# A change to a kernel

A Trainium2 kernel in Tile. Each change is traced through the code before it is run; then its result is given, and at the end why.

## The inputs

From the reference program:

~~~python
kernel_name = 'mk_cond_seq_d4_seqx_r4_36b2bd'
~~~

The reference program's inputs, by name, type and shape:

~~~text
x: float32 [64, 64, 256]
cond_256: float32 [64, 64]
L0_cond_norm_w: float32 [256, 64]
L0_cond_up_w: float32 [2048, 256]
L0_cond_down_w: float32 [256, 1024]
L1_cond_attn_gamma_w: float32 [256, 64]
L1_cond_attn_beta_w: float32 [256, 64]
L1_cond_W_q: float32 [256, 256]
L1_cond_W_k: float32 [256, 256]
L1_cond_W_v: float32 [256, 256]
L1_cond_W_o: float32 [256, 256]
L1_cond_attn_alpha_w: float32 [256, 64]
L1_cond_ffn_gamma_w: float32 [256, 64]
L1_cond_ffn_beta_w: float32 [256, 64]
L1_cond_gate_w: float32 [1024, 256]
L1_cond_hidden_w: float32 [1024, 256]
L1_cond_out_w: float32 [256, 1024]
L1_cond_out_b: float32 [256]
L1_cond_ffn_alpha_w: float32 [256, 64]
L2_cond_weight: float32 [256]
L2_cond_bias: float32 [256]
L2_cond_lin_w: float32 [256, 64]
L2_cond_lin_b: float32 [256]
L3_cond_Wd: float32 [128, 256]
L3_cond_bd: float32 [128]
L3_cond_Wu: float32 [256, 128]
L3_cond_bu: float32 [256]
L3_cond_Wdd: float32 [32768, 64]
L3_cond_bdd: float32 [32768]
L3_cond_Wdu: float32 [32768, 64]
L3_cond_bdu: float32 [32768]
~~~

## The kernel

This version passes the check below. Parts that the changes do not touch are left out, as marked.

~~~python
from contextlib import ExitStack
import concourse.bass as bass
import concourse.tile as tile
from concourse import mybir
from concourse.masks import make_identity
from concourse._compat import with_exitstack
F32 = mybir.dt.float32
F32R = mybir.dt.float32r
BF16 = mybir.dt.bfloat16
AF = mybir.ActivationFunctionType
ALU = mybir.AluOpType
AX = mybir.AxisListType
PSUM = bass.MemoryType.PSUM
DRAM = bass.MemoryType.DRAM
P = 128
NB = 64
L = 64
D = 256
NTOK = NB * L
T = 512
NBLK = NTOK // T
BB = T // L
TT = T // P
FF = 1024
# ... lines 25 to 33 stand in the diff
    i = 0
    for _ in main[0]:
        i += 1
        for k, (g, cnt) in enumerate(others):
            while done[k] < cnt * i // n:
                if next(g, None) is None:
                    done[k] = cnt
                    break
                done[k] += 1
    for g, _ in others:
        for _ in g:
            pass
@with_exitstack
def tile_kernel(ctx: ExitStack, tc, xT, x, condT, cw, upT, downT, qkvT, woT, ghT, outT_w,
                vecs, rows, g1, g2, out):
    nc = tc.nc
# ... lines 50 to 56 stand in the diff
        return ps[0].tile([P, 512], F32, tag=tag, bufs=bufs, name=f"{name}_{uid[0]}")
    x1d = dram.tile([NTOK, D], F32, name="x1d")
    x2d = dram.tile([NTOK, D], F32, name="x2d")
    alphad = dram.tile([2, NB, D], F32, name="alphad")
    s1d = dram.tile([2, NB, 128, BN], F32, name="s1d")
    s2d = dram.tile([2, NB, 64, D], F32, name="s2d")
    ident = const.tile([P, P], F32, name="ident")
    make_identity(nc, ident)
    nhalf = const.tile([P, TT], F32, name="nhalf")
    nc.gpsimd.memset(nhalf, -0.5)
    ones = const.tile([P, P], F32, name="ones")
    nc.gpsimd.memset(ones, 1.0)
    par = const.tile([P, 2], F32, name="par")
    part = const.tile([P, 1], mybir.dt.int32, name="part")
    nc.gpsimd.iota(part, pattern=[[0, 1]], base=0, channel_multiplier=1)
    pbit = const.tile([P, 1], mybir.dt.int32, name="pbit")
    nc.vector.tensor_scalar(pbit, part, 16, None, ALU.bitwise_and)
    pf = const.tile([P, 1], F32, name="pf")
    nc.vector.tensor_copy(pf, pbit)
    nc.vector.tensor_scalar(par[:, 1:2], pf, 1.0 / 16.0, None, ALU.mult)
    nc.vector.tensor_scalar(par[:, 0:1], pf, -1.0 / 16.0, 1.0, ALU.mult, ALU.add)
    ct = const.tile([64, NB], F32, name="ct")
    nc.sync.dma_start(out=ct, in_=condT)
    cwt = const.tile([64, 8, D], F32, name="cwt")
    nc.sync.dma_start(out=cwt, in_=cw)
    vc = const.tile([P, 7, 2], F32, name="vc")
    nc.scalar.dma_start(out=vc, in_=vecs)
    bo_tm = const.tile([P, D], F32, name="bo_tm")
    nc.scalar.dma_start(out=bo_tm, in_=rows[0:1, :].broadcast_to([P, D]))
    cv = const.tile([P, 8, 2, NB], F32, name="cv")
    for v in range(8):
        pb = bank("cv")
        for c in range(2):
            nc.tensor.matmul(pb[:, c * NB:(c + 1) * NB], lhsT=cwt[:, v, c * P:(c + 1) * P], rhs=ct,
                             start=True, stop=True)
        src = pb[:, 0:2 * NB].rearrange("p (c b) -> p c b", c=2)
        if v == V_NORM:
            nc.vector.tensor_scalar(cv[:, v], src, 1.0, None, ALU.add)
        elif v == V_LIN:
            th = const.tile([P, 2, NB], F32, name="th")
            for c in range(2):
                nc.scalar.activation(th[:, c], src[:, c], AF.Tanh, bias=vc[:, 3, c:c + 1])
                nc.vector.tensor_scalar(th[:, c], th[:, c], vc[:, 2, c:c + 1], vc[:, 1, c:c + 1],
                                        ALU.add, ALU.mult)
                nc.vector.tensor_scalar(cv[:, v, c], th[:, c], vc[:, 2, c:c + 1], None, ALU.add)
        else:
            nc.vector.tensor_copy(cv[:, v], src)
    w2 = const.tile([P, 2], F32, name="w2")
    nc.vector.tensor_tensor(w2, vc[:, 1, :], vc[:, 1, :], ALU.mult)
    for i, v in enumerate((V_AA, V_FA)):
        pb = bank("al")
        nc.tensor.matmul(pb[:NB, :D], lhsT=ct, rhs=cwt[:, v, :], start=True, stop=True)
        al = const.tile([NB, D], F32, name=f"al{i}")
        nc.vector.tensor_copy(al, pb[:NB, :D])
        nc.sync.dma_start(out=alphad[i], in_=al)
    gl = const.tile([66, NB], F32, name="gl")
    nc.scalar.mul(gl[0:64], ct, 0.1)
    nc.vector.memset(gl[64:66], 1.0)
    nc.vector.memset(gl[64:65], 0.1)
    stage = ctx.enter_context(tc.tile_pool(name="stage", bufs=2))
    def split_in(name, src, kc, n):
        hi = wts.tile([P, kc, n], F32R, name=f"{name}_hi")
        lo = wts.tile([P, kc, n], F32R, name=f"{name}_lo")
        step = 512 if n % 512 == 0 else 256
        v = src.rearrange("(c p) n -> p c n", p=P)
        for c in range(kc):
            for j in range(0, n, step):
                uid[0] += 1
                st = stage.tile([P, 512], F32, tag="st", name=f"st{uid[0]}")
                nc.sync.dma_start(out=st[:, :step], in_=v[:, c, j:j + step])
                nc.scalar.copy(hi[:, c, j:j + step], st[:, :step])
                nc.vector.tensor_tensor(lo[:, c, j:j + step], st[:, :step],
                                        hi[:, c, j:j + step].bitcast(F32), ALU.subtract)
        return hi, lo
    def mm3(out, l, r, first, last):
        nc.tensor.matmul(out, lhsT=l[0], rhs=r[0], start=first, stop=False)
        nc.tensor.matmul(out, lhsT=l[0], rhs=r[1], start=False, stop=False)
        nc.tensor.matmul(out, lhsT=l[1], rhs=r[0], start=False, stop=last)
    def rsqrt(pool, ss, scale, eps, name):
        ms = pool.tile([P, TT], F32, tag="ms", name=f"ms_{name}")
        nc.gpsimd.tensor_scalar(ms, ss, scale, eps, ALU.mult, ALU.add)
        rs = pool.tile([P, TT], F32, tag="rs", name=f"rs_{name}")
        nc.gpsimd.tensor_tensor(rs, ms, nhalf, ALU.pow)
        return rs
    def bc(v, c, b0):
        return cv[:, v, c, b0:b0 + BB].unsqueeze(2).broadcast_to([P, BB, L])
    def b3(ap):
        return ap.rearrange("p (b l) -> p b l", l=L)
    def gen_steps(pool):
        for which, (g, sd) in enumerate(((g1, s1d), (g2, s2d))):
            sflat = sd.rearrange("s b x y -> s b (x y)")
            W = 512
            for k in range(16384 // W):
                gt = pool.tile([66, 2, W], F32, tag="gt", bufs=2, name=f"gt{which}_{k}")
                nc.scalar.dma_start(out=gt, in_=g.rearrange("k (s r) -> k s r", s=2)[:, :, k * W:(k + 1) * W])
                stg = pool.tile([P, W], F32, tag="stg", bufs=2, name=f"stg{which}_{k}")
                for j in range(W // 512):
                    pb = bank("gen")
# ... lines 155 to 157 left out
                    if j % 2 == 0:
                        nc.scalar.copy(stg[:, j * 512:(j + 1) * 512], pb)
                    else:
                        nc.vector.tensor_copy(stg[:, j * 512:(j + 1) * 512], pb)
                    yield True
                for s in range(2):
                    nc.scalar.dma_start(out=sflat[s, :, k * W:(k + 1) * W], in_=stg[s * 64:(s + 1) * 64, :])
    def l0_steps(pool, up, wq, wm):
        blk, til = {}, {}
        def prep(i):
            t0, b0 = i * T, i * BB
            xf = pool.tile([P, 2, T], F32, tag="xf", bufs=1, name=f"xf{i}")
            nc.sync.dma_start(out=xf, in_=xT.rearrange("(c p) t -> p c t", p=P)[:, :, t0:t0 + T])
            xt = pool.tile([P, TT, D], F32, tag="xt", bufs=2, name=f"xt{i}")
            nc.sync.dma_start(out=xt, in_=x[t0:t0 + T, :].rearrange("(t p) d -> p t d", p=P))
            ss = pool.tile([P, TT], F32, tag="ss", bufs=2, name=f"ss{i}")
            for t in range(TT):
                junk = pool.tile([P, D], F32, tag="junk", bufs=1, name=f"junk{i}_{t}")
                nc.scalar.activation(junk, xt[:, t], AF.Square, accum_out=ss[:, t:t + 1])
            rs = rsqrt(pool, ss, 1.0 / D, 1e-6, f"l0_{i}")
            xh = pool.tile([P, 2, T], F32R, tag="xh", bufs=2, name=f"xh{i}")
            xl = pool.tile([P, 2, T], F32R, tag="xl", bufs=2, name=f"xl{i}")
            for c in range(2):
                xs = pool.tile([P, T], F32, tag="xs", bufs=2, name=f"xs{i}_{c}")
                nc.vector.tensor_tensor(b3(xs), b3(xf[:, c]), bc(V_NORM, c, b0), ALU.mult)
                nc.scalar.copy(xh[:, c], xs)
                nc.vector.tensor_tensor(xl[:, c], xs, xh[:, c].bitcast(F32), ALU.subtract)
            x1 = pool.tile([P, TT, D], F32, tag="x1", bufs=2, name=f"x1_{i}")
            blk[i] = (xt, rs, xh, xl, x1)
        def upper(g_, ch):
            i, t = divmod(g_, TT)
            xt, rs, xh, xl, x1 = blk[i]
            ts = slice(t * P, (t + 1) * P)
            if ch == 0:
                til[g_] = pool.tile([P, FF], F32, tag="h", bufs=2, name=f"h{g_}")
            h = til[g_]
            pg, pv = bank("pg"), bank("pv")
            for dst, off in ((pg, FF), (pv, 0)):
                o = off + ch * 512
                for c in range(2):
                    mm3(dst, (xh[:, c, ts], xl[:, c, ts]),
                        (up[0][:, c, o:o + 512], up[1][:, c, o:o + 512]), c == 0, c == 1)
            g = pool.tile([P, 512], F32, tag="g", bufs=2, name=f"g{g_}_{ch}")
            nc.scalar.activation(g, pg, AF.Gelu, scale=rs[:, t:t + 1])
            nc.vector.scalar_tensor_tensor(h[:, ch * 512:(ch + 1) * 512], pv, rs[:, t:t + 1], g,
                                           ALU.mult, ALU.mult)
        def quant(g_):
            h = til[g_]
            am = pool.tile([P, 4], F32, tag="am", bufs=4, name=f"am{g_}")
            nc.vector.tensor_reduce(am[:, 0:1], h, AX.X, ALU.max, apply_absolute_value=True)
            nc.vector.tensor_scalar(am[:, 1:2], am[:, 0:1], 1e-5, 1.0 / 127.0, ALU.max, ALU.mult)
            nc.vector.reciprocal(am[:, 2:3], am[:, 1:2])
            nc.vector.tensor_scalar(am[:, 3:4], am[:, 1:2], wm, None, ALU.mult)
            hm = pool.tile([P, FF], F32, tag="hm", bufs=1, name=f"hm{g_}")
            nc.vector.tensor_scalar(hm, h, am[:, 2:3], MAGIC, ALU.mult, ALU.add)
            q = pool.tile([P, FF], BF16, tag="q", bufs=2, name=f"q{g_}")
            nc.vector.tensor_scalar(q, hm, -MAGIC, 127.0, ALU.add, ALU.min)
            qt = pool.tile([P, 8, P], BF16, tag="qt", bufs=3, name=f"qt{g_}")
            nc.sync.dma_start_transpose(out=qt, in_=q)
            til[g_] = (am, qt)
        def lower(g_):
            i, t = divmod(g_, TT)
            xt, rs, xh, xl, x1 = blk[i]
            am, qt = til.pop(g_)
            py = bank("py")
            for f in range(8):
                nc.tensor.matmul(py[:, :D], lhsT=qt[:, f, :], rhs=wq[:, f, :], start=f == 0, stop=f == 7)
            nc.vector.scalar_tensor_tensor(x1[:, t], py[:, :D], am[:, 3:4], xt[:, t], ALU.mult, ALU.add)
            if t == TT - 1:
                t0 = i * T
                nc.sync.dma_start(out=x1d[t0:t0 + T, :].rearrange("(t p) d -> p t d", p=P), in_=x1)
                del blk[i]
        n = NBLK * TT
        prep(0)
        for g_ in range(n + 2):
            if g_ < n:
                upper(g_, 0)
                yield True
                upper(g_, 1)
                if g_ % TT == 1 and g_ // TT + 1 < NBLK:
                    prep(g_ // TT + 1)
                quant(g_)
# ... lines 240 to 246 stand in the diff
        up = split_in("up", upT, 2, 2 * FF)
        wts = keep
        wq = upw.tile([P, 8, D], BF16, name="wq")
        wd = [pool.tile([P, 4, D], F32, tag="h", bufs=2, name=f"wd{j}") for j in range(2)]
        sa = const.tile([P, 2], F32, name="sa")
        dv = downT.rearrange("(f p) d -> p f d", p=P)
        for j in range(2):
            nc.sync.dma_start(out=wd[j], in_=dv[:, 4 * j:4 * j + 4, :])
            wj = pool.tile([P, 4, D], F32, tag="hm", bufs=1, name=f"wj{j}")
            nc.scalar.activation(wj, wd[j], AF.Abs, accum_out=sa[:, j:j + 1])
        sb = const.tile([P, 4], F32, name="sb")
        nc.vector.tensor_tensor(sb[:, 0:1], sa[:, 0:1], sa[:, 1:2], ALU.add)
        pb = bank("wm")
        nc.tensor.matmul(pb[:, 0:1], lhsT=ones, rhs=sb[:, 0:1], start=True, stop=True)
        nc.vector.tensor_scalar(sb[:, 1:2], pb[:, 0:1], 1.0 / (FF * D), 1e-5, ALU.mult, ALU.max)
        nc.vector.reciprocal(sb[:, 2:3], sb[:, 1:2])
        wm = sb[:, 1:2]
        for j in range(2):
            wj = pool.tile([P, 4, D], F32, tag="hm", bufs=1, name=f"wk{j}")
            nc.vector.tensor_scalar(wj, wd[j], sb[:, 2:3], MAGIC, ALU.mult, ALU.add)
            nc.vector.tensor_scalar(wj, wj, -MAGIC, 1.0, ALU.add, ALU.min)
            nc.vector.tensor_scalar(wq[:, 4 * j:4 * j + 4, :], wj, -1.0, None, ALU.max)
        drive((l0_steps(pool, up, wq, wm), NBLK * TT * 2), (gen_steps(pool), 64))
    qkv = split_in("qkv", qkvT, 2, 3 * D)
# ... lines 271 to 278 stand in the diff
            nc.scalar.activation(junk, x1[:, t], AF.Square, accum_out=ss[:, t:t + 1])
        rs = rsqrt(pool, ss, 1.0 / D, 1e-6, f"{name}{i}")
        xn = pool.tile([P, TT, D], F32, tag="xn", bufs=1, name=f"xn{name}{i}")
        for t in range(TT):
# ... lines 283 to 443 stand in the diff
            for tp in range(TT // 2):
# ... lines 445 to 450 stand in the diff
                    nc.vector.bn_stats(st[:, t], x3[:, t])
                    nc.vector.bn_aggr(mv[:, t], st[:, t])
# ... lines 453 to 503 stand in the diff
           L1_cond_hidden_w, L1_cond_out_w, L1_cond_out_b, L1_cond_ffn_alpha_w, L2_cond_weight,
           L2_cond_bias, L2_cond_lin_w, L2_cond_lin_b, L3_cond_Wd, L3_cond_bd, L3_cond_Wu,
           L3_cond_bu, L3_cond_Wdd, L3_cond_bdd, L3_cond_Wdu, L3_cond_bdu):
    import numpy as np
    import concourse.bacc as bacc
    from concourse.bass_utils import run_bass_kernel_spmd
    def col(v):
        v = np.asarray(v)
        if v.shape[0] == P:
            return np.stack([v, v], axis=1)
        return v.reshape(2, P).T
    xa = np.asarray(x).reshape(NTOK, D)
    cws = [L0_cond_norm_w, L1_cond_attn_gamma_w, L1_cond_attn_beta_w, L1_cond_attn_alpha_w,
           L1_cond_ffn_gamma_w, L1_cond_ffn_beta_w, L1_cond_ffn_alpha_w, L2_cond_lin_w]
    wv = np.asarray(L1_cond_W_v).reshape(8, 2, 16, D).transpose(1, 0, 2, 3).reshape(D, D)
    qkvT = np.concatenate([np.asarray(L1_cond_W_q).T, np.asarray(L1_cond_W_k).T, wv.T], axis=1)
    ghT = np.concatenate([np.asarray(L1_cond_gate_w).T, np.asarray(L1_cond_hidden_w).T], axis=1)
    vecs = np.stack([col(v) for v in (L1_cond_out_b, L2_cond_weight, L2_cond_bias, L2_cond_lin_b,
                                      L3_cond_bu, L3_cond_bd, L3_cond_bu)], axis=1)
    def gmat(w, b, base, n0, n1):
        wt = np.asarray(w).reshape(n0, n1, 64).transpose(2, 1, 0).reshape(64, n0 * n1)
        bt = np.asarray(b).reshape(n0, n1).T.reshape(1, n0 * n1)
        return np.concatenate([wt, bt, np.asarray(base).T.reshape(1, n0 * n1)], axis=0)
    arrays = {
        "xT": xa.T, "x": xa, "condT": np.asarray(cond_256).T,
        "cw": np.stack([np.asarray(w).T for w in cws], axis=1),
        "upT": np.asarray(L0_cond_up_w).T, "downT": np.asarray(L0_cond_down_w).T,
        "qkvT": qkvT, "woT": np.asarray(L1_cond_W_o).T, "ghT": ghT,
        "outT_w": np.asarray(L1_cond_out_w).T, "vecs": vecs,
        "rows": np.asarray(L1_cond_out_b).reshape(1, D),
        "g1": gmat(L3_cond_Wdd, L3_cond_bdd, L3_cond_Wd, BN, D),
        "g2": gmat(L3_cond_Wdu, L3_cond_bdu, L3_cond_Wu, D, BN),
    }
    arrays = {k: np.ascontiguousarray(v) for k, v in arrays.items()}
    nc = bacc.Bacc("TRN2", target_bir_lowering=False, num_devices=1)
    args = {k: nc.dram_tensor(f"in_{k}", v.shape, mybir.dt.from_np(v.dtype), kind="ExternalInput").ap()
            for k, v in arrays.items()}
    args["out"] = nc.dram_tensor("out_y", (D, NTOK), F32, kind="ExternalOutput").ap()
    with tile.TileContext(nc) as tc:
        tile_kernel(tc, **args)
    r = run_bass_kernel_spmd(nc, [{f"in_{k}": v for k, v in arrays.items()}], core_ids=[0])
    got = r.results[0]["out_y"]
    return np.ascontiguousarray(np.asarray(got).T.reshape(NB, L, D))
~~~

## The check

Each version is built for the chip and then run in the instruction-level simulator with its race detector on. The run must end, and the outputs must be finite and agree with the reference within bounds. A version can fail by a data race, a semaphore race, a deadlock, NaN or inf, wrong values, a read of memory that it has not written, or a refusal by the build. The simulator fills memory that was never written with NaN and refuses most reads of bytes that still belong to an earlier tile. Tile gives a tile its slot at its first write; tiles of one tag take their slots in the order in which the code first writes them, while other ready work may be reordered; a deadlock over slots is found when the kernel is built. The race detector takes semaphore waits and drains, with what follows from them, as order. Queue order serves between TensorE's matmuls and transposes, except in the row-tile case below; on another engine it does not order a compute instruction's write after an earlier compute instruction's read, whatever the distance. It also counts as data races, when nothing orders them, two engines on one PSUM bank and 32-partition quadrant, reads included; two matmuls from different row tiles of one tiling mode into one bank and quadrant; and two Pool instructions in which different Q7 cores both read or both write the same 16 partitions, the cores being counted from each operand's start partition. A wait on an engine's compute instruction covers its earlier compute instructions. Most reads of SBUF or PSUM bytes last written under another tensor's name are refused, padding included.

## Change 1, to the kernel above

~~~diff
--- before.py
+++ after.py
@@ -25,9 +25,6 @@
 BN = 128
 MAGIC = 12582912.0
 V_NORM, V_AG, V_AB, V_AA, V_FG, V_FB, V_FA, V_LIN = range(8)
-def interleave(*gens):
-    runs = [list(g) for g in gens]
-    return runs
 def drive(main, *others):
     n = max(1, main[1])
     done = [0] * len(others)
@@ -50,7 +47,8 @@
     const = ctx.enter_context(tc.tile_pool(name="const", bufs=1))
     wts = ctx.enter_context(tc.tile_pool(name="wts", bufs=1))
     dram = ctx.enter_context(tc.tile_pool(name="dram", bufs=1, space=DRAM))
-    ps = [ctx.enter_context(tc.tile_pool(name="ps", bufs=8, space=PSUM))]
+    ph1 = ExitStack()
+    ps = [ph1.enter_context(tc.tile_pool(name="ps1", bufs=8, space=PSUM))]
     uid = [0]
     def bank(name="b", tag="bank", bufs=8):
         uid[0] += 1
@@ -240,7 +238,7 @@
             if g_ >= 2:
                 lower(g_ - 2)
             yield True
-    with ExitStack() as ph:
+    with ph1 as ph:
         pool = ph.enter_context(tc.tile_pool(name="p1", bufs=1))
         upw = ph.enter_context(tc.tile_pool(name="upw", bufs=1))
         keep, wts = wts, upw
@@ -271,8 +269,7 @@
     wo = split_in("wo", woT, 2, D)
     gh = split_in("gh", ghT, 2, 2 * FF)
     wout = split_in("wout", outT_w, 8, D)
-    def norm_fm(pool, x1, i, vg, vb, name):
-        b0 = i * BB
+    def norm_tm(pool, x1, i, name):
         ss = pool.tile([P, TT], F32, tag="ss", bufs=2, name=f"ss{name}{i}")
         for t in range(TT):
             junk = pool.tile([P, D], F32, tag="junk", bufs=1, name=f"junk{name}{i}_{t}")
@@ -283,161 +280,210 @@
             nc.vector.tensor_scalar(xn[:, t], x1[:, t], rs[:, t:t + 1], None, ALU.mult)
         xh = pool.tile([P, 2, T], F32R, tag="xh", bufs=2, name=f"xh{name}{i}")
         xl = pool.tile([P, 2, T], F32R, tag="xl", bufs=2, name=f"xl{name}{i}")
-        for c in range(2):
-            pt = bank("pt")
-            for t in range(TT):
-                nc.tensor.transpose(pt[:, t * P:(t + 1) * P], xn[:, t, c * P:(c + 1) * P], ident)
-            xg = pool.tile([P, T], F32, tag="xg", bufs=2, name=f"xg{name}{i}_{c}")
-            nc.vector.tensor_tensor(b3(xg), b3(pt), bc(vg, c, b0), ALU.mult)
-            nc.vector.tensor_tensor(b3(xg), b3(xg), bc(vb, c, b0), ALU.add)
-            nc.scalar.copy(xh[:, c], xg)
-            nc.vector.tensor_tensor(xl[:, c], xg, xh[:, c].bitcast(F32), ALU.subtract)
-        return xh, xl
+        return xn, xh, xl
+    def norm_fm(pool, xn, xh, xl, i, c, vg, vb, pt):
+        b0 = i * BB
+        for t in range(TT):
+            nc.tensor.transpose(pt[:, t * P:(t + 1) * P], xn[:, t, c * P:(c + 1) * P], ident)
+        uid[0] += 1
+        xg = pool.tile([P, T], F32, tag="xg", bufs=2, name=f"xg{uid[0]}")
+        nc.vector.tensor_tensor(b3(xg), b3(pt), bc(vg, c, b0), ALU.mult)
+        nc.vector.tensor_tensor(b3(xg), b3(xg), bc(vb, c, b0), ALU.add)
+        nc.scalar.copy(xh[:, c], xg)
+        nc.vector.tensor_tensor(xl[:, c], xg, xh[:, c].bitcast(F32), ALU.subtract)
     def load_alpha(pool, which, i):
-        at = pool.tile([P, TT, D], F32, tag="alpha", bufs=1, name=f"alpha{which}_{i}")
+        at = pool.tile([P, TT, D], F32, tag="alpha", bufs=2, name=f"alpha{which}_{i}")
         for h in range(2):
             src = alphad[which, i * BB:(i + 1) * BB, :].rearrange("(t h) d -> h t d", h=2)[h:h + 1]
             nc.scalar.dma_start(out=at[h * 64:(h + 1) * 64], in_=src.broadcast_to([64, TT, D]))
         return at
-    def attn_steps(pool, vxs):
-        for i in range(NBLK):
-            t0, b0 = i * T, i * BB
-            x1 = pool.tile([P, TT, D], F32, tag="x1", bufs=2, name=f"ax1_{i}")
-            nc.sync.dma_start(out=x1, in_=x1d[t0:t0 + T, :].rearrange("(t p) d -> p t d", p=P))
+    def load_block(pool, src, i):
+        xb = pool.tile([P, TT, D], F32, tag="x1", bufs=2, name=f"{src.name}_{i}")
+        nc.sync.dma_start(out=xb, in_=src[i * T:(i + 1) * T, :].rearrange("(t p) d -> p t d", p=P))
+        return xb
+    def attention(pool, vx):
+        blk, units = {}, {}
+        def start(i):
+            x1 = load_block(pool, x1d, i)
             at = load_alpha(pool, 0, i)
-            xh, xl = norm_fm(pool, x1, i, V_AG, V_AB, "a")
-            yield True
-            vx = vxs[0]
+            blk[i] = dict(x1=x1, at=at, n=norm_tm(pool, x1, i, "a"))
+        def norm(i, c):
+            xn, xh, xl = blk[i]["n"]
+            norm_fm(pool, xn, xh, xl, i, c, V_AG, V_AB, bank("pt", "mm", 3))
+        def val(i):
+            _, xh, xl = blk[i]["n"]
             for tp in range(TT // 2):
-                pv = bank("v")
+                pv = bank("v", "mm", 3)
                 for u in range(2):
                     t = 2 * tp + u
                     ts = slice(t * P, (t + 1) * P)
                     for c in range(2):
                         mm3(pv[:, u * D:(u + 1) * D], (xh[:, c, ts], xl[:, c, ts]),
                             (qkv[0][:, c, 2 * D:], qkv[1][:, c, 2 * D:]), c == 0, c == 1)
-                for u in range(2):
-                    t = 2 * tp + u
-                    for e in range(2):
-                        nc.scalar.copy(vx[:, t, e, :, e * 16:(e + 1) * 16],
-                                       pv[:, u * D + e * P:u * D + (e + 1) * P].rearrange("p (h d) -> p h d", d=16))
+                for e in range(2):
+                    nc.scalar.copy(
+                        vx[:, 2 * tp:2 * tp + 2, e, :, e * 16:(e + 1) * 16],
+                        pv.rearrange("p (u e h d) -> p u e h d", u=2, e=2, d=16)[:, :, e])
             vb = pool.tile([P, TT, 2, 8, 32], F32, tag="vb", bufs=2, name=f"vb{i}")
             for e in range(2):
                 for h in range(2):
                     nc.sync.dma_start(out=vb[e * 64:(e + 1) * 64, :, h], in_=vx[h * 64:(h + 1) * 64, :, e])
-            qf = pool.tile([P, 2, T], F32, tag="qf", bufs=1, name=f"qf{i}")
-            kb = pool.tile([P, 2, BB, 2, L], F32, tag="kb", bufs=2, name=f"kb{i}")
-            for m in range(2):
-                pq, pk = bank("q"), bank("k")
-                for dst, off in ((pq, 0), (pk, D)):
-                    o = slice(off + m * P, off + (m + 1) * P)
-                    for c in range(2):
-                        mm3(dst, (qkv[0][:, c, o], qkv[1][:, c, o]), (xh[:, c], xl[:, c]), c == 0, c == 1)
-                nc.vector.tensor_copy(qf[:, m], pq)
-                for e in range(2):
-                    nc.scalar.activation(kb[:, m, :, e, :], b3(pk), AF.Copy, scale=par[:, e:e + 1])
-            yield True
-            oh = pool.tile([P, 2, T], F32R, tag="oh", bufs=1, name=f"oh{i}")
-            ol = pool.tile([P, 2, T], F32R, tag="ol", bufs=1, name=f"ol{i}")
-            for tp in range(TT // 2):
-                pS = [bank("S") for _ in range(4)]
-                for u in range(2):
-                    for m in range(2):
-                        for h in range(2):
-                            b = 4 * tp + 2 * u + h
-                            for j in range(4):
-                                js = slice(32 * j, 32 * (j + 1))
-                                nc.tensor.matmul(pS[j][h * 64:(h + 1) * 64, (2 * u + m) * P:(2 * u + m + 1) * P],
-                                                 lhsT=qf[js, m, b * L:(b + 1) * L],
-                                                 rhs=kb[js, m, b].rearrange("p e l -> p (e l)"),
-                                                 start=True, stop=True, tile_position=(32 * j, 64 * h))
-                po = bank("o")
-                rz = pool.tile([P, 4, 4, 2], F32, tag="rz", bufs=2, name=f"rz{i}_{tp}")
-                for j in range(4):
-                    sv = b3(pS[j])
-                    mx = pool.tile([P, 2, 8], F32, tag="mx", bufs=3, name=f"mx{i}_{tp}_{j}")
-                    nc.vector.tensor_reduce(mx[:, 0], sv, AX.X, ALU.max)
-                    ex = pool.tile([P, 512], F32, tag="ex", bufs=2, name=f"ex{i}_{tp}_{j}")
-                    nc.vector.tensor_tensor(b3(ex), sv, mx[:, 0].unsqueeze(2).broadcast_to([P, 8, L]), ALU.subtract)
-                    pe = pool.tile([P, 512], F32, tag="pe", bufs=3, name=f"pe{i}_{tp}_{j}")
-                    nc.scalar.activation(pe, ex, AF.Exp, scale=0.25)
-                    nc.vector.tensor_reduce(mx[:, 1], b3(pe), AX.X, ALU.add)
-                    nc.vector.reciprocal(rz[:, :, j], mx[:, 1].rearrange("p (a h) -> p a h", h=2))
-                    pT = bank("pT")
-                    for a in range(4):
-                        nc.tensor.transpose(pT[:, a * P:(a + 1) * P], pe[:, a * P:(a + 1) * P], ident)
-                    pts = pool.tile([P, 512], F32, tag="pts", bufs=3, name=f"pts{i}_{tp}_{j}")
-                    nc.scalar.copy(pts, pT)
-                    for u in range(2):
-                        for m in range(2):
-                            for h in range(2):
-                                o = (2 * u + m) * P + h * 64
-                                nc.tensor.matmul(po[32 * j:32 * (j + 1), o:o + 64],
-                                                 lhsT=vb[:, 2 * tp + u, h, 4 * m + j, :], rhs=pts[:, o:o + 64],
-                                                 start=True, stop=True, tile_position=(0, 32 * j))
-                    yield True
-                rp = pool.tile([P, 32, 16], F32, tag="rp", bufs=1, name=f"rp{i}_{tp}")
-                nc.vector.tensor_copy(rp, rz.rearrange("p a j h -> p (a j h)").unsqueeze(2).broadcast_to([P, 32, 16]))
-                pr = bank("pr")
-                for a in range(4):
-                    nc.tensor.transpose(pr[:, a * P:(a + 1) * P], rp[:, 8 * a:8 * a + 8].rearrange("p h d -> p (h d)"), ident)
-                of = pool.tile([P, 512], F32, tag="of", bufs=2, name=f"of{i}_{tp}")
-                nc.scalar.copy(of, po)
-                o2 = pool.tile([P, 2, 2, P], F32, tag="o2", bufs=2, name=f"o2{i}_{tp}")
-                nc.vector.tensor_tensor(o2.rearrange("p t m q -> p (t m q)"), of, pr, ALU.mult)
-                ts = slice(tp * 2 * P, (tp + 1) * 2 * P)
-                src = o2.rearrange("p t m q -> p m t q")
-                nc.scalar.copy(oh[:, :, ts].rearrange("p m (t q) -> p m t q", t=2), src)
-                nc.vector.tensor_tensor(ol[:, :, ts].rearrange("p m (t q) -> p m t q", t=2), src,
-                                        oh[:, :, ts].bitcast(F32).rearrange("p m (t q) -> p m t q", t=2), ALU.subtract)
-            x2 = pool.tile([P, TT, D], F32, tag="x2", bufs=1, name=f"ax2_{i}")
-            for tp in range(TT // 2):
-                py = bank("wo")
-                for u in range(2):
-                    t = 2 * tp + u
-                    ts = slice(t * P, (t + 1) * P)
-                    for c in range(2):
-                        mm3(py[:, u * D:(u + 1) * D], (oh[:, c, ts], ol[:, c, ts]), (wo[0][:, c], wo[1][:, c]),
-                            c == 0, c == 1)
-                dst = x2[:, 2 * tp:2 * tp + 2]
-                nc.vector.tensor_tensor(dst, py.rearrange("p (t d) -> p t d", d=D), at[:, 2 * tp:2 * tp + 2], ALU.mult)
-                nc.vector.tensor_tensor(dst, dst, x1[:, 2 * tp:2 * tp + 2], ALU.add)
-            nc.sync.dma_start(out=x2d[t0:t0 + T, :].rearrange("(t p) d -> p t d", p=P), in_=x2)
-            yield True
-    with tc.tile_pool(name="p2", bufs=1) as pool:
-        vxs = [pool.tile([P, TT, 2, 8, 32], F32, name=f"vx{j}") for j in range(1)]
-        for v in vxs:
-            nc.gpsimd.memset(v, 0.0)
-        for _ in attn_steps(pool, vxs):
-            pass
-    def ffn_steps(pool):
-        for i in range(NBLK):
-            t0, b0 = i * T, i * BB
-            x2 = pool.tile([P, TT, D], F32, tag="x1", bufs=2, name=f"fx2_{i}")
-            nc.sync.dma_start(out=x2, in_=x2d[t0:t0 + T, :].rearrange("(t p) d -> p t d", p=P))
+            blk[i]["vb"] = vb
+            blk[i]["qf"] = pool.tile([P, 2, T], F32, tag="qf", bufs=2, name=f"qf{i}")
+            blk[i]["kb"] = pool.tile([P, 2, BB, 2, L], F32, tag="kb", bufs=2, name=f"kb{i}")
+        def qk(i, m):
+            _, xh, xl = blk[i]["n"]
+            qf, kb = blk[i]["qf"], blk[i]["kb"]
+            pq, pk = bank("q", "mm", 3), bank("k", "mm", 3)
+            for dst, off in ((pk, D), (pq, 0)):
+                o = slice(off + m * P, off + (m + 1) * P)
+                for c in range(2):
+                    mm3(dst, (qkv[0][:, c, o], qkv[1][:, c, o]), (xh[:, c], xl[:, c]), c == 0, c == 1)
+            for e in range(2):
+                nc.scalar.activation(kb[:, m, :, e, :], b3(pk), AF.Copy, scale=par[:, e:e + 1])
+            nc.scalar.copy(qf[:, m], pq)
+        def score(n):
+            i, tp, j = n // 8, n // 4 % 2, n % 4
+            qf, kb = blk[i]["qf"], blk[i]["kb"]
+            pS = bank("S", "S", 2)
+            js = slice(32 * j, 32 * (j + 1))
+            for u in range(2):
+                for m in range(2):
+                    for h in range(2):
+                        b = 4 * tp + 2 * u + h
+                        nc.tensor.matmul(pS[h * 64:(h + 1) * 64, (2 * u + m) * P:(2 * u + m + 1) * P],
+                                         lhsT=qf[js, m, b * L:(b + 1) * L],
+                                         rhs=kb[js, m, b].rearrange("p e l -> p (e l)"),
+                                         start=True, stop=True, tile_position=(32 * j, 64 * h))
+            if j == 0:
+                blk[i]["rz"] = pool.tile([P, 4, 4, 2], F32, tag="rz", bufs=2, name=f"rz{n}")
+            rz = blk[i]["rz"]
+            sv = b3(pS)
+            mx = pool.tile([P, 2, 8], F32, tag="mx", bufs=3, name=f"mx{n}")
+            nc.vector.tensor_reduce(mx[:, 0], sv, AX.X, ALU.max)
+            ex = pool.tile([P, 512], F32, tag="ex", bufs=2, name=f"ex{n}")
+            nc.vector.tensor_tensor(b3(ex), sv, mx[:, 0].unsqueeze(2).broadcast_to([P, 8, L]), ALU.subtract)
+            pe = pool.tile([P, 512], F32, tag="pe", bufs=3, name=f"pe{n}")
+            nc.scalar.activation(pe, ex, AF.Exp, scale=0.25)
+            nc.vector.tensor_reduce(mx[:, 1], b3(pe), AX.X, ALU.add)
+            nc.vector.reciprocal(rz[:, :, j], mx[:, 1].rearrange("p (a h) -> p a h", h=2))
+            units[n] = (pe, rz)
+        def turn(n):
+            pe, rz = units[n]
+            pT = bank("pT", "pT", 2)
+            for a in range(4):
+                nc.tensor.transpose(pT[:, a * P:(a + 1) * P], pe[:, a * P:(a + 1) * P], ident)
+            pts = pool.tile([P, 512], F32, tag="pts", bufs=2, name=f"pts{n}")
+            nc.scalar.copy(pts, pT)
+            units[n] = (pts, rz)
+        def weigh(n):
+            i, tp, j = n // 8, n // 4 % 2, n % 4
+            pts, rz = units.pop(n)
+            if j == 0:
+                blk[i]["po"] = bank("o", "po", 1)
+            po, vb = blk[i]["po"], blk[i]["vb"]
+            for u in range(2):
+                for m in range(2):
+                    for h in range(2):
+                        o = (2 * u + m) * P + h * 64
+                        nc.tensor.matmul(po[32 * j:32 * (j + 1), o:o + 64],
+                                         lhsT=vb[:, 2 * tp + u, h, 4 * m + j, :], rhs=pts[:, o:o + 64],
+                                         start=True, stop=True, tile_position=(0, 32 * j))
+            if j < 3:
+                return
+            rp = pool.tile([P, 32, 16], F32, tag="rp", bufs=1, name=f"rp{n}")
+            nc.vector.tensor_copy(rp, rz.rearrange("p a j h -> p (a j h)").unsqueeze(2).broadcast_to([P, 32, 16]))
+            pr = bank("pr", "mm", 3)
+            for a in range(4):
+                nc.tensor.transpose(pr[:, a * P:(a + 1) * P], rp[:, 8 * a:8 * a + 8].rearrange("p h d -> p (h d)"), ident)
+            of = pool.tile([P, 512], F32, tag="of", bufs=1, name=f"of{n}")
+            nc.scalar.copy(of, po)
+            o2 = pool.tile([P, 2, 2, P], F32, tag="o2", bufs=1, name=f"o2{n}")
+            nc.vector.tensor_tensor(o2.rearrange("p t m q -> p (t m q)"), of, pr, ALU.mult)
+            oh = pool.tile([P, 2, 2, P], F32R, tag="oh", bufs=2, name=f"oh{n}")
+            ol = pool.tile([P, 2, 2, P], F32R, tag="ol", bufs=2, name=f"ol{n}")
+            nc.scalar.copy(oh, o2)
+            nc.vector.tensor_tensor(ol, o2, oh.bitcast(F32), ALU.subtract)
+            units[n] = (oh, ol)
+        def project(n):
+            i, tp = n // 8, n // 4 % 2
+            oh, ol = units.pop(n)
+            if tp == 0:
+                blk[i]["x2"] = pool.tile([P, TT, D], F32, tag="x2", bufs=1, name=f"ax2_{i}")
+            x1, at, x2 = blk[i]["x1"], blk[i]["at"], blk[i]["x2"]
+            py = bank("wo", "mm", 3)
+            for u in range(2):
+                for c in range(2):
+                    mm3(py[:, u * D:(u + 1) * D], (oh[:, u, c], ol[:, u, c]), (wo[0][:, c], wo[1][:, c]),
+                        c == 0, c == 1)
+            dst = x2[:, 2 * tp:2 * tp + 2]
+            nc.vector.tensor_tensor(dst, py.rearrange("p (t d) -> p t d", d=D), at[:, 2 * tp:2 * tp + 2], ALU.mult)
+            nc.vector.tensor_tensor(dst, dst, x1[:, 2 * tp:2 * tp + 2], ALU.add)
+            if tp == 1:
+                nc.sync.dma_start(out=x2d[i * T:(i + 1) * T, :].rearrange("(t p) d -> p t d", p=P), in_=x2)
+                del blk[i]
+        def ahead(i, k):
+            if i < NBLK:
+                [lambda: start(i), lambda: None, lambda: norm(i, 0), lambda: norm(i, 1), lambda: None,
+                 lambda: val(i), lambda: qk(i, 0), lambda: qk(i, 1)][k]()
+        for k in range(8):
+            ahead(0, k)
+        N = NBLK * 8
+        for n in range(N + 6):
+            if n < N:
+                score(n)
+                ahead(n // 8 + 1, n % 8)
+            if 0 <= n - 2 < N:
+                turn(n - 2)
+            if 0 <= n - 3 < N:
+                weigh(n - 3)
+            if 0 <= n - 5 < N and (n - 5) % 4 == 3:
+                project(n - 5)
+    with ExitStack() as ph:
+        pool = ph.enter_context(tc.tile_pool(name="p2", bufs=1))
+        ps[0] = ph.enter_context(tc.tile_pool(name="ps2", bufs=1, space=PSUM))
+        vx = pool.tile([P, TT, 2, 8, 32], F32, name="vx")
+        nc.gpsimd.memset(vx, 0.0)
+        attention(pool, vx)
+    def feed_forward(pool):
+        blk, units = {}, {}
+        def start(i):
+            x2 = load_block(pool, x2d, i)
             at = load_alpha(pool, 1, i)
-            xh, xl = norm_fm(pool, x2, i, V_FG, V_FB, "f")
-            yield True
-            acc = [bank("acc"), bank("acc")]
-            for f in range(8):
-                pg, pv = bank("fg"), bank("fh")
-                for dst, off in ((pg, 0), (pv, FF)):
-                    o = slice(off + f * P, off + (f + 1) * P)
-                    for c in range(2):
-                        mm3(dst, (gh[0][:, c, o], gh[1][:, c, o]), (xh[:, c], xl[:, c]), c == 0, c == 1)
-                sg = pool.tile([P, T], F32, tag="sg", bufs=2, name=f"sg{i}_{f}")
-                nc.scalar.activation(sg, pg, AF.Silu)
-                hh = pool.tile([P, T], F32, tag="hh", bufs=2, name=f"hh{i}_{f}")
-                nc.vector.tensor_tensor(hh, pv, sg, ALU.mult)
-                h_hi = pool.tile([P, T], F32R, tag="hhi", bufs=2, name=f"hhi{i}_{f}")
-                nc.scalar.copy(h_hi, hh)
-                h_lo = pool.tile([P, T], F32R, tag="hlo", bufs=2, name=f"hlo{i}_{f}")
-                nc.vector.tensor_tensor(h_lo, hh, h_hi.bitcast(F32), ALU.subtract)
-                for t in range(TT):
-                    ts = slice(t * P, (t + 1) * P)
-                    mm3(acc[t // 2][:, (t % 2) * D:(t % 2 + 1) * D], (h_hi[:, ts], h_lo[:, ts]),
-                        (wout[0][:, f], wout[1][:, f]), f == 0 and t % 2 == 0, f == 7 and t % 2 == 1)
-                yield True
+            blk[i] = dict(x2=x2, at=at, n=norm_tm(pool, x2, i, "f"))
+        def norm(i, c):
+            xn, xh, xl = blk[i]["n"]
+            norm_fm(pool, xn, xh, xl, i, c, V_FG, V_FB, bank("pt", "mm", 2))
+        def inner(n):
+            i, f = divmod(n, 8)
+            _, xh, xl = blk[i]["n"]
+            pg, pv = bank("fg", "gh", 4), bank("fh", "gh", 4)
+            for dst, off in ((pg, 0), (pv, FF)):
+                o = slice(off + f * P, off + (f + 1) * P)
+                for c in range(2):
+                    mm3(dst, (gh[0][:, c, o], gh[1][:, c, o]), (xh[:, c], xl[:, c]), c == 0, c == 1)
+            sg = pool.tile([P, T], F32, tag="sg", bufs=2, name=f"sg{n}")
+            nc.scalar.activation(sg, pg, AF.Silu)
+            hh = pool.tile([P, T], F32, tag="hh", bufs=2, name=f"hh{n}")
+            nc.vector.tensor_tensor(hh, pv, sg, ALU.mult)
+            h_hi = pool.tile([P, T], F32R, tag="hhi", bufs=2, name=f"hhi{n}")
+            nc.scalar.copy(h_hi, hh)
+            h_lo = pool.tile([P, T], F32R, tag="hlo", bufs=2, name=f"hlo{n}")
+            nc.vector.tensor_tensor(h_lo, hh, h_hi.bitcast(F32), ALU.subtract)
+            units[n] = (h_hi, h_lo)
+        def outer(n):
+            i, f = divmod(n, 8)
+            h_hi, h_lo = units.pop(n)
+            if f == 0:
+                blk[i]["acc"] = [bank("acc", "acc", 2) for _ in range(2)]
+            acc = blk[i]["acc"]
+            for t in range(TT):
+                ts = slice(t * P, (t + 1) * P)
+                mm3(acc[t // 2][:, (t % 2) * D:(t % 2 + 1) * D], (h_hi[:, ts], h_lo[:, ts]),
+                    (wout[0][:, f], wout[1][:, f]), f == 0 and t % 2 == 0, f == 7 and t % 2 == 1)
+            if f < 7:
+                return
+            x2, at = blk[i]["x2"], blk[i]["at"]
             x3 = pool.tile([P, TT, D], F32, tag="x3", bufs=1, name=f"x3_{i}")
             st = pool.tile([P, TT, 6], F32, tag="bst", bufs=2, name=f"bst{i}")
             mv = pool.tile([P, TT, 2], F32, tag="bmv", bufs=2, name=f"bmv{i}")
@@ -445,6 +491,8 @@
                 dst = x3[:, 2 * tp:2 * tp + 2]
                 nc.vector.tensor_tensor(dst, acc[tp].rearrange("p (t d) -> p t d", d=D),
                                         bo_tm.unsqueeze(1).broadcast_to([P, 2, D]), ALU.add)
+            for tp in range(TT // 2):
+                dst = x3[:, 2 * tp:2 * tp + 2]
                 nc.vector.tensor_tensor(dst, dst, at[:, 2 * tp:2 * tp + 2], ALU.mult)
                 nc.vector.tensor_tensor(dst, dst, x2[:, 2 * tp:2 * tp + 2], ALU.add)
                 for t in (2 * tp, 2 * tp + 1):
@@ -453,51 +501,79 @@
             rs = rsqrt(pool, mv[:, :, 1], 1.0, 1e-5, f"ln{i}")
             for t in range(TT):
                 nc.vector.tensor_scalar(x3[:, t], x3[:, t], mv[:, t, 0:1], rs[:, t:t + 1], ALU.subtract, ALU.mult)
-            x4 = pool.tile([P, 2, T], F32, tag="x4", bufs=1, name=f"x4_{i}")
-            for c in range(2):
-                pt = bank("pt3")
-                for t in range(TT):
-                    nc.tensor.transpose(pt[:, t * P:(t + 1) * P], x3[:, t, c * P:(c + 1) * P], ident)
-                nc.vector.scalar_tensor_tensor(b3(x4[:, c]), b3(pt), w2[:, c:c + 1], bc(V_LIN, c, b0),
-                                               ALU.mult, ALU.add)
-            yield True
-            pd = bank("down")
-            pu = [bank("up"), bank("up")]
             wds, wus = [], []
             for k in range(2):
-                bs = slice(b0 + 4 * k, b0 + 4 * k + 4)
-                wd_t = pool.tile([P, 4, 2, BN], F32, tag="wd", bufs=2, name=f"wd{i}_{k}")
+                bs = slice(i * BB + 4 * k, i * BB + 4 * k + 4)
+                wd_t = pool.tile([P, 4, 2, BN], F32, tag="wd", bufs=3, name=f"wd{i}_{k}")
                 for c in range(2):
                     nc.sync.dma_start(out=wd_t[:, :, c, :], in_=s1d[c, bs].rearrange("b d n -> d b n"))
-                wu_t = pool.tile([P, 4, D], F32, tag="wu", bufs=2, name=f"wu{i}_{k}")
+                wu_t = pool.tile([P, 4, D], F32, tag="wu", bufs=3, name=f"wu{i}_{k}")
                 for s in range(2):
                     nc.scalar.dma_start(out=wu_t[s * 64:(s + 1) * 64], in_=s2d[s, bs].rearrange("b n d -> n b d"))
                 wds.append(wd_t)
                 wus.append(wu_t)
-            for b in range(BB):
-                bl = slice(b * L, (b + 1) * L)
-                for c in range(2):
-                    for s in range(2):
-                        nc.tensor.matmul(pd[s * 64:(s + 1) * 64, bl],
-                                         lhsT=wds[b // 4][:, b % 4, c, s * 64:(s + 1) * 64], rhs=x4[:, c, bl],
-                                         start=c == 0, stop=c == 1, tile_position=(0, 64 * s))
-            dn = pool.tile([P, T], F32, tag="dn", bufs=1, name=f"dn{i}")
-            nc.scalar.activation(dn, pd, AF.Relu, bias=vc[:, 5, 0:1])
-            for b in range(BB):
-                bl = slice(b * L, (b + 1) * L)
-                for c in range(2):
+            blk[i] = dict(x3=x3, wds=wds, wus=wus)
+        def late(i, k):
+            if not 0 <= i < NBLK:
+                return
+            B = blk[i]
+            if k == 2:
+                B["x4"] = x4 = pool.tile([P, 2, T], F32, tag="x4", bufs=1, name=f"x4_{i}")
+            if k in (2, 3):
+                c = k - 2
+                pt = bank("pt3", "mm", 2)
+                for t in range(TT):
+                    nc.tensor.transpose(pt[:, t * P:(t + 1) * P], B["x3"][:, t, c * P:(c + 1) * P], ident)
+                nc.vector.scalar_tensor_tensor(b3(B["x4"][:, c]), b3(pt), w2[:, c:c + 1], bc(V_LIN, c, i * BB),
+                                               ALU.mult, ALU.add)
+            if k == 5:
+                pd = bank("down", "mm", 2)
+                for b in range(BB):
+                    bl = slice(b * L, (b + 1) * L)
+                    for c in range(2):
+                        for s in range(2):
+                            nc.tensor.matmul(pd[s * 64:(s + 1) * 64, bl],
+                                             lhsT=B["wds"][b // 4][:, b % 4, c, s * 64:(s + 1) * 64],
+                                             rhs=B["x4"][:, c, bl],
+                                             start=c == 0, stop=c == 1, tile_position=(0, 64 * s))
+                B["dn"] = dn = pool.tile([P, T], F32, tag="dn", bufs=1, name=f"dn{i}")
+                nc.scalar.activation(dn, pd, AF.Relu, bias=vc[:, 5, 0:1])
+                B["yo"] = pool.tile([P, 2, T], F32, tag="yo", bufs=1, name=f"yo{i}")
+            if k in (6, 7):
+                c = k - 6
+                pu = bank("up", "mm", 2)
+                for b in range(BB):
+                    bl = slice(b * L, (b + 1) * L)
                     for s in range(2):
                         o = c * P + s * 64
-                        nc.tensor.matmul(pu[c][s * 64:(s + 1) * 64, bl], lhsT=wus[b // 4][:, b % 4, o:o + 64],
-                                         rhs=dn[:, bl], start=True, stop=True, tile_position=(0, 64 * s))
-            yo = pool.tile([P, 2, T], F32, tag="yo", bufs=1, name=f"yo{i}")
-            for c in range(2):
-                nc.vector.scalar_tensor_tensor(yo[:, c], pu[c], vc[:, 4, c:c + 1], x4[:, c], ALU.add, ALU.add)
-            nc.sync.dma_start(out=out.rearrange("(c p) t -> p c t", p=P)[:, :, t0:t0 + T], in_=yo)
-            yield True
-    with tc.tile_pool(name="p3", bufs=1) as pool:
-        for _ in ffn_steps(pool):
-            pass
+                        nc.tensor.matmul(pu[s * 64:(s + 1) * 64, bl], lhsT=B["wus"][b // 4][:, b % 4, o:o + 64],
+                                         rhs=B["dn"][:, bl], start=True, stop=True, tile_position=(0, 64 * s))
+                nc.vector.scalar_tensor_tensor(B["yo"][:, c], pu, vc[:, 4, c:c + 1], B["x4"][:, c], ALU.add, ALU.add)
+                if c == 1:
+                    nc.sync.dma_start(out=out.rearrange("(c p) t -> p c t", p=P)[:, :, i * T:(i + 1) * T], in_=B["yo"])
+                    del blk[i]
+        start(0)
+        norm(0, 0)
+        norm(0, 1)
+        N = NBLK * 8
+        for n in range(N + 9):
+            i, f = divmod(n, 8)
+            if n < N:
+                inner(n)
+            if 0 <= n - 1 < N:
+                outer(n - 1)
+            if i + 1 < NBLK:
+                if f == 2:
+                    start(i + 1)
+                if f == 4:
+                    norm(i + 1, 0)
+                if f == 5:
+                    norm(i + 1, 1)
+            late(i - 1, f)
+    with ExitStack() as ph:
+        pool = ph.enter_context(tc.tile_pool(name="p3", bufs=1))
+        ps[0] = ph.enter_context(tc.tile_pool(name="ps3", bufs=1, space=PSUM))
+        feed_forward(pool)
 def kernel(x, cond_256, L0_cond_norm_w, L0_cond_up_w, L0_cond_down_w, L1_cond_attn_gamma_w,
            L1_cond_attn_beta_w, L1_cond_W_q, L1_cond_W_k, L1_cond_W_v, L1_cond_W_o,
            L1_cond_attn_alpha_w, L1_cond_ffn_gamma_w, L1_cond_ffn_beta_w, L1_cond_gate_w,
~~~

### Trace

1. Hunks in order.
 - `interleave` is removed.
 - PSUM pool `ps1` moves onto `ph1`, which closes after phase 1.
 - `norm_fm` is split into `norm_tm` and `norm_fm`. Tags `xn`, `xh`, `xl` and `xg` stay.
 - `alpha` goes from one slot to two. `load_block` puts block loads in tag `x1`, bufs=2.
 - Attention becomes a skewed pipeline. PSUM tags are mm 3, S 2, pT 2, po 1. `qf` is 2, `pts` 2, `of` and `o2` 1, `oh` and `ol` 2.
 - The feed-forward becomes a pipeline. PSUM tags are gh 4, acc 2, mm 2. `wd` and `wu` have 3 slots.
 - Each phase has its own PSUM pool, through `ps[0]`.

2. Does the removed `interleave` leave a caller? The printed lines use only `drive`. No printed caller remains; part of the unchanged text is omitted.

3. Do the PSUM banks fit? Each bank tile is [P, 512] F32, which is 2 KiB. Phase 2 has 3+2+2+1 = 8 and phase 3 has 4+2+2 = 8. `ps1` closes before `ps2` opens, since `with ph1 as ph` ends first. `stage`, an SBUF pool, was opened after `ps1` and outlives it. The spaces differ, and the printed text does not show whether closing order across spaces matters. That is a small residual risk.

4. Does phase 2 fit in SBUF? In bytes per partition:
 - const: 512+32+512+128+256+8192+64+1024+4096+512+32+2048+256+64 = 17728.
 - wts: qkv 12288, wo 4096, gh 32768, wout 16384, in total 65536. stage: 4096. Running sum 87360.
 - p2: junk 1024, xn 4096, xh and xl 16384, xg 4096, alpha 8192, x1 8192, vx 8192, vb 16384, qf 8192, kb 16384, ex 4096, pe 6144, pts 4096, rp, of and o2 6144, oh and ol 8192, x2 4096. That is 123904, plus about 576 of small tiles, so 124480.
 - Total 211840, against 208 KiB = 212992. It fits by 1152 bytes, provided the limit is exactly 208 KiB; the Trainium skill's SBUF page gives that figure as approximate. Phase 3 holds about 97 KiB or less of its own and is smaller.

5. Do different row tiles meet in one bank? `score(n)` takes a fresh `pS` per j. Every matmul in it uses `tile_position=(32 * j, 64 * h)` with one j, so one row tile per bank. A slot comes back only after DVE's reduce and subtract have read it. `weigh` uses `(0, 32 * j)`, row 0 throughout. The old form kept banks separate per j as well, and the new one closes on the single `bank("S", "S", 2)` per call.

6. Are the new operands legal? `nc.scalar.copy(vx[:, 2 * tp:2 * tp + 2, e, :, e * 16:(e + 1) * 16], ...)` has dims p, u, h, d. The source, after `[:, :, e]`, is also p, u, h, d, of sizes 128, 2, 8, 16. `oh[:, u, c]` is [128, 128] from a [P, 2, 2, P] tile, and `o2` is t, m, q, so u and c index the same order. Values look right.

7. Attention, first trips. Before the loop, `ahead(0, k)` runs k=0..7, so block 0 is fully prepared. At n=0..7, `ahead(1, n)` prepares block 1: x1(1) is loaded at n=0, and its norms come at n=2 and n=3. Tag `x1` then holds x1(0) and x1(1), both slots.

8. Middle trip. At n=8, `ahead(n // 8 + 1, n % 8)` is `ahead(2, 0)`, which is `start(2)`. `load_block` writes x1(2), the third tile of `tag="x1", bufs=2`. It needs x1(0)'s slot. Who reads x1(0) last? `project` runs under `(n - 5) % 4 == 3`. For block 0 that is n-5=3 at n=8 and n-5=7 at n=12. The latter executes `nc.vector.tensor_tensor(dst, dst, x1[:, 2 * tp:2 * tp + 2], ALU.add)` with tp=1. So the load standing at n=8 has to wait for an instruction standing at n=12. `alpha` has the same shape: at(2) needs at(0), which `project(7)` also reads.

9. Is that wait merely a delay? Ready work may pass a blocked load, so `turn` and the PE work of `weigh` could go ahead. The question is whether `project(7)` can be reached without anything that depends on x1(2). The shared PSUM tag `mm` decides, because its tiles are first written in code order. From n=8:
 - n=8: `project(3)` takes `wo`.
 - n=10: `ahead(2, 2)` is `norm(2, 0)` and takes `pt`. Then `weigh(7)`, with j=3, takes `pr`.
 - n=11: `norm(2, 1)` takes `pt`.
 - n=12: `project(7)` takes `wo`.
 
 The first write of `pt` for `norm(2, 0)` is `nc.tensor.transpose(pt[...], xn[:, t, ...], ident)`. xn(2) comes from `nc.vector.tensor_scalar(xn[:, t], x1[:, t], rs[...])` on x1(2).

10. Closing the chain:
 - x1(2)'s load waits for x1(0)'s release.
 - The release waits for `project(7)`'s add.
 - That add follows the multiply reading `py`, a `wo` tile of tag `mm`.
 - That tile may be first written only after both `pt` tiles of block 2.
 - Those need xn(2), hence x1(2).
 
 `project(7)` also needs oh(7), made from `pr`, and `pr` stands behind `pt` of `norm(2, 0)` in the same tag. The cycle therefore closes twice. A free `mm` slot does not help, since order rather than count blocks it. It needs no particular timing.

11. Could the chain be cut by lifetime? `blk[i]` keeps x1(0) until `del blk[i]` inside `project(7)`, and a release depends on all accessors anyway. Nothing copies x1(0) elsewhere.

12. Does phase 3 repeat this? `start(i + 1)` is at f=2 of block i. `outer(8i+7)`, the last reader of x2(i) and at(i), runs at n=8i+8, and `start(i + 2)` at n=8i+10. Two slots suffice. `acc` for block i+1 is taken at n=8i+9, after its reads in code. `wd` and `wu` of block i are read by f=7 of the next block, before the next allocation. At the end, `late(NBLK, 0)` returns at its guard. No fault there.

13. Other phase-2 tags. vb(2) is written at n=13, and vb(0) is last read by `weigh(7)` at n=10. qf(2) and kb(2) come at n=14, after `score(7)`. Only `x1` and `alpha` are one slot short.

14. Weighing. The slot cycle of steps 8 to 10 is certain for block 2 under the stated tag order and is met while scheduling. The tight SBUF sum and the closing order of `ps1` are only possible refusals. The forecast is a deadlock over slots found at build.

Verdict before the run: it deadlocks (chance of passing: 6 in 100).

### Result

The version deadlocked.

~~~text
DeadlockException: Deadlock detected!
Tile x1d_66_2_3421 (needed by I-3422, InstDMACopy from kernel.py::302) is waiting for a slot of tag 'x1' of pool 'p2' (bufs=2); all of that tag's slots are held by x1d_66_0_2934, x1d_66_1_3068.
Tile alpha0_2_3423 (needed by I-3424, InstDMACopy from kernel.py::298) is waiting for a slot of tag 'alpha' of pool 'p2' (bufs=2); all of that tag's slots are held by alpha0_0_2936, alpha0_1_3070.
Tile rp11_3776 (needed by I-3777, InstTensorCopy from kernel.py::395) is waiting for a slot of tag 'rp' of pool 'p2' (bufs=1); all of that tag's slots are held by rp7_3551.
Tile of11_3783 (needed by I-3784, InstTensorCopy from kernel.py::400) is waiting for a slot of tag 'of' of pool 'p2' (bufs=1); all of that tag's slots are held by of7_3558.
Tile o_336_3832 (needed by I-3833, InstMatmult from kernel.py::389) is waiting for a slot of tag 'po' of pool 'ps2' (bufs=1); all of that tag's slots are held by o_319_3600.
Tile pts14_3889 (needed by I-3890, InstTensorCopy from kernel.py::377) is waiting for a slot of tag 'pts' of pool 'p2' (bufs=2); all of that tag's slots are held by pts12_3766, pts13_3830.
If the tiles on a line above must be live at the same time, raise bufs= for their tag or give some of them another tag.
  line 618, in kernel: with tile.TileContext(nc) as tc:
~~~

## Trying a fix

Steps 8 to 10 found this: `x1d_66_2_3421` and `alpha0_2_3423` wait while blocks 0 and 1 hold both slots of `x1` and `alpha`. Three `x1` slots are needed; loading alpha inside `project` lets phase 2 use one `alpha` slot, paying for the third.

~~~diff
--- before.py
+++ after.py
@@ -293,5 +293,5 @@
         nc.vector.tensor_tensor(xl[:, c], xg, xh[:, c].bitcast(F32), ALU.subtract)
     def load_alpha(pool, which, i):
-        at = pool.tile([P, TT, D], F32, tag="alpha", bufs=2, name=f"alpha{which}_{i}")
+        at = pool.tile([P, TT, D], F32, tag="alpha", bufs=1 + which, name=f"alpha{which}_{i}")
         for h in range(2):
             src = alphad[which, i * BB:(i + 1) * BB, :].rearrange("(t h) d -> h t d", h=2)[h:h + 1]
@@ -299,5 +299,5 @@
         return at
     def load_block(pool, src, i):
-        xb = pool.tile([P, TT, D], F32, tag="x1", bufs=2, name=f"{src.name}_{i}")
+        xb = pool.tile([P, TT, D], F32, tag="x1", bufs=3, name=f"{src.name}_{i}")
         nc.sync.dma_start(out=xb, in_=src[i * T:(i + 1) * T, :].rearrange("(t p) d -> p t d", p=P))
         return xb
@@ -306,6 +306,5 @@
         def start(i):
             x1 = load_block(pool, x1d, i)
-            at = load_alpha(pool, 0, i)
-            blk[i] = dict(x1=x1, at=at, n=norm_tm(pool, x1, i, "a"))
+            blk[i] = dict(x1=x1, n=norm_tm(pool, x1, i, "a"))
         def norm(i, c):
             xn, xh, xl = blk[i]["n"]
@@ -411,4 +410,5 @@
             if tp == 0:
                 blk[i]["x2"] = pool.tile([P, TT, D], F32, tag="x2", bufs=1, name=f"ax2_{i}")
+                blk[i]["at"] = load_alpha(pool, 0, i)
             x1, at, x2 = blk[i]["x1"], blk[i]["at"], blk[i]["x2"]
             py = bank("wo", "mm", 3)
~~~

x1(3) at n=16 now reuses x1(0), last read at n=12; alpha(1) is loaded at n=16, after alpha(0)'s last read. Every other phase-2 tag is reused only after its last reader in code order. The third `x1` slot adds 4096 bytes and the dropped `alpha` slot returns them, so the sum stays 211840, tight against 212992. A space refusal or a hidden race is the remaining risk. Chance of passing: 84 in 100.

The patched version passed the check.

The run confirms that three `x1` slots with one phase-2 `alpha` slot schedule and agree with the reference; the patched version was not run on a chip. The patch cures the fault for the check. It gives up the early alpha load: each now stands in the iteration whose multiply first reads it. Phase 3 also gets a third `x1` slot, 4096 bytes per partition, which its code order does not need. No hunk was tested alone.

## Why change 1 failed

By the stated Tile rule, tiles of one tag are first written in code order. So a load may stand ahead of the read that frees its slot only if that read needs nothing that waits for the load, through data or through the order of a tag. Here the shared tag `mm` put `pr` behind `pt`. Before the change, each trip of `attn_steps` loaded a block, read it for the last time and then went on to the next, so code order itself was a possible order, even with one `alpha` slot.

On a chip. The build stops while the instructions are being ordered, so no program exists and nothing reaches a chip.

The trace in hindsight. The forecast was right. Steps 8 to 10 decided it and hold. The `const` sum of 17728, the phase total of 211840, the margin of 1152 and the n values of steps 7 to 13 all recount. The message shows both slots of `x1` and of `alpha` held, as step 13 expects. Only the `x1` wait lies on the cycle of step 10. Nothing that `project(7)` needs reads at(2), so by the code the `alpha` wait is a consequence and would clear once `project(7)` could run. No run tried three `x1` slots with two phase-2 `alpha` slots.

Step 2 rested partly on left-out text, and step 3 left the closing order of `ps1` and `stage` open. The patched version has both unchanged, so both doubts are settled for the build. Its equal phase-2 SBUF sum likewise settles the fit in step 4. The patched version tests step 12 only in part: phase 3 keeps two `alpha` slots there but has three of `x1`; that two `x1` slots suffice follows from the order of the code.

To carry over. When loads for a later block are moved ahead of the current block's last stage, compare the iteration that first writes each tag's next tile with the one that last reads the tile whose slot it needs. If the write comes first, check whether data or the order of any tag, here the shared `mm`, makes that last reader depend on the blocked load. If neither does, and that reader needs nothing else that waits for the load, the load only waits.
